# Quantised transformer block with grouped attention, output projection and gated feed-forward

A Trainium2 kernel in raw Bass, and a series of changes to it. Each change is traced through the code, then its result is given.

The kernel normalises four blocks of 512 tokens and rounds them to an 8-bit float grid. It then runs eight groups of self- and cross-attention heads, an output projection and a gated feed-forward layer. Each group's weights arrive in four chunks of 128 rows that take turns in the two halves of `w_raw`. A chunk is centred and scaled in place and then split into a high and a low bf16 part in `wide`: the Scalar engine copies the high part and the Vector engine subtracts to get the low one. The engines run separate instruction streams, and counting semaphores such as `w_step`, `w_scaled`, `w_hi_done`, `w_ready` and `ln_z` order every hand-over. Some semaphores start with a credit, as `dve.sem_inc(w_ready, W_FREE)` does, so that the first loads need not wait.

## The inputs

The reference program's inputs, by name, type and shape:

~~~text
x: float32 [4, 512, 512]
ctx_2048: float32 [4, 512, 512]
L0_xattn_ln_w: float32 [512]
L0_xattn_ln_b: float32 [512]
L0_xattn_wq: float32 [2048, 512]
L0_xattn_wq_scale: float32 []
L0_xattn_q_in_scale: float32 [512]
L0_xattn_wqx: float32 [2048, 512]
L0_xattn_wqx_scale: float32 []
L0_xattn_qx_in_scale: float32 [512]
L0_xattn_wk: float32 [1024, 512]
L0_xattn_wk_scale: float32 []
L0_xattn_k_in_scale: float32 [512]
L0_xattn_wv: float32 [1024, 512]
L0_xattn_wv_scale: float32 []
L0_xattn_v_in_scale: float32 [512]
L0_xattn_w_kv_x: float32 [2048, 512]
L0_xattn_qln_w: float32 [128]
L0_xattn_qln_b: float32 [128]
L0_xattn_kln_w: float32 [128]
L0_xattn_kln_b: float32 [128]
L0_xattn_qxln_w: float32 [128]
L0_xattn_qxln_b: float32 [128]
L0_xattn_kxln_w: float32 [128]
L0_xattn_kxln_b: float32 [128]
L0_xattn_wproj: float32 [512, 4096]
L0_xattn_proj_w_scale: float32 []
L0_xattn_proj_in_scale: float32 []
L0_xattn_proj_smooth: float32 [4096]
L0_ffn_wq_gate: int32 [1408, 512]
L0_ffn_s_gate: float32 [1408]
L0_ffn_wq_up: int32 [1408, 512]
L0_ffn_s_up: float32 [1408]
L0_ffn_wq_down: int32 [512, 1408]
L0_ffn_s_down: float32 [512]
~~~

## The kernel

This version passes the check below. Parts that the changes do not touch are left out, as marked.

~~~python
import itertools
from contextlib import ExitStack
import numpy as np
import concourse.bass as bass
from concourse import mybir
F32 = mybir.dt.float32
BF16 = mybir.dt.bfloat16
I16 = mybir.dt.int16
I32 = mybir.dt.int32
ALU = mybir.AluOpType
ACT = mybir.ActivationFunctionType
AX_X = mybir.AxisListType.X
P = 128
B, T, DM = 4, 512, 512
NTOK = B * T
G, D = 8, 128
HPG = 2
NH = G * HPG
CH = DM // P
TT = T // P
HID = 1408
HC = HID // P
SETS = 4
GW = 8 * D
WP_HALF = 2 * NH // 2
HEADS = 2 * HPG
UNITS = HEADS * TT
TILES = 2 * TT
EPS = 1e-5
FP8_MAX = 448.0
ZERO_POINT = 128.0
EXPONENT = 0x7F80
MIN_BINADE = 2.0 ** -6
KEEP4 = 24.0
MAX_BINADE = 256.0
PP_BUFS = 4
PT_BUFS = 4
FREE = 1
W_FREE = 2
QUANT_STEPS = 4
WP_CASTS, FFN_CASTS = 4, 5
COLS = {}
# ... lines 43 to 46 left out
NCOLS = sum(n for _, n in COLS.values())
def block_kernel(nc, x, ctx_t, w_group, w_proj, w_ffn, cols, s_down, out):
# ... lines 49 to 52 left out
    heads_dram = nc.dram_tensor("quantised_heads", (B, G, P, HEADS * T), BF16, kind="Internal").ap()
    packed = nc.dram_tensor("packed_weights", (P, (G * HEADS + HC) * DM + CH * 2 * HID), BF16, kind="Internal").ap()
    smooth_dram = nc.dram_tensor("inverse_smooth", (G, HEADS * D), F32, kind="Internal").ap()
    stack = ExitStack()
    with stack:
        def sb(name, shape, dt):
            return stack.enter_context(nc.sbuf_tensor(name, shape, dt))
        def psum(name):
            return stack.enter_context(nc.psum_tensor(name, [P, 512], F32))
        def sem(name):
            return stack.enter_context(nc.semaphore(name))
# ... lines 64 to 76 left out
        centre = sb("centre", [P, 8], F32)
        minus_half = sb("minus_half", [P, TT], F32)
        stats = sb("stats", [P, TT, 6], F32)
        moments = sb("moments", [P, TT, 2], F32)
        spread = sb("spread", [P, TT], F32)
        neg_mean = sb("neg_mean", [P, TT], F32)
        rstd = sb("rstd", [P, TT], F32)
        shift = sb("shift", [P, TT], F32)
        w_sum = sb("w_sum", [P, 8], F32)
        w_mean = sb("w_mean", [P, 8], F32)
        w_shift = sb("w_shift", [P, 2 * 8], F32)
        wcentre = sb("wcentre", [P, CH * 8], F32)
        neg_max = sb("neg_max", [P, 4], F32)
        r_sum = sb("r_sum", [P, 4], F32)
        sq_sum = sb("sq_sum", [P, 2, 4], F32)
        head_rstd = sb("head_rstd", [P, 2, 4], F32)
        warm = sb("warm", [P, 1], F32)
        class Carve:
            def __init__(self, region):
                self.region, self.at = region, 0
            def __call__(self, shape, dt):
                n = int(np.prod(shape)) * (2 if dt in (F32, I32) else 1)
                v = self.region[:, self.at:self.at + n]
                self.at += n
                if dt != BF16:
                    v = v.bitcast(dt)
                if len(shape) == 1:
                    return v
                names = "abcde"[:len(shape)]
                return v.rearrange(f"p ({' '.join(names)}) -> p {' '.join(names)}",
                                   **{k: s for k, s in zip(names[1:], shape[1:])})
        def c_(name, i=0, n=1):
            at = COLS[name][0] + i
            return col[:, at:at + n]
        RB = (SETS + 2) * CH * T
        PART, PAR = CH * GW, 2 * CH * GW
# ... lines 113 to 118 left out
        W_FIRST = B * RB
        def w_par(par, at, n):
            start = W_FIRST + PAR + at
            return wide[:, bass.ds(start - par * PAR, n)]
        def home(at):
            carve = Carve(wide)
            carve.at = at
            return carve
# ... lines 127 to 139 left out
        def ctx_in(b):
            return ctx_raw[:] if b < 2 else x_in[:, b % 2]
        def wp_rows(r, n):
            half, at = divmod(r, WP_HALF)
            return (wp_high if half else wp_low)[:, at:at + n]
# ... lines 145 to 180 left out
        IN_BANKS = [*ps_o, ps_y]
        ps_up = ps_o
        EARLY_BANKS = [*ps_pj, ps_qt]
        OUT_BANKS = [*EARLY_BANKS, ps_s[1]]
        START_BANKS = [*ps_pj, *ps_s]
        def raw(c):
            return w_raw[:, bass.ds((c % 2) * GW, GW)]
        waited_act = sem("waited_act")
        waited_dve = sem("waited_dve")
        waited_sp = sem("waited_sp")
        smooth_in = sem("smooth_in")
        smooth_inverted = sem("smooth_inverted")
        smooth_out = sem("smooth_out")
        cols_in = sem("cols_in")
        ident_zero = sem("ident_zero")
        ones_set = sem("ones_set")
        const_ready = sem("const_ready")
        scales_ready = sem("scales_ready")
        wcentre_set = sem("wcentre_set")
        first_x = [sem(f"first_x{tt}") for tt in range(TT)]
        x_loaded = [sem(f"x_loaded{i}") for i in range(2)]
        ctx_loaded = sem("ctx_loaded")
        ctx_hi_done = sem("ctx_hi_done")
        ctx_lo_done = sem("ctx_lo_done")
        ln_step = sem("ln_step")
        ln_var = sem("ln_var")
        ln_pow = sem("ln_pow")
        ln_rstd = sem("ln_rstd")
        ln_z = sem("ln_z")
        zt_done = sem("zt_done")
        in_scaled = sem("in_scaled")
        quant_step = sem("quant_step")
        xq_done = sem("xq_done")
        w_loaded = sem("w_loaded")
        w_half = [sem(f"w_half{i}") for i in range(2)]
        w_step = sem("w_step")
        w_scaled = sem("w_scaled")
        w_hi_done = sem("w_hi_done")
        w_ready = sem("w_ready")
        proj_done = sem("proj_done")
        sq_done = sem("sq_done")
        vhi_done = sem("vhi_done")
        vlo_done = sem("vlo_done")
        red_done = sem("red_done")
        rstd_done = sem("rstd_done")
        qn_done = sem("qn_done")
        qt_done = sem("qt_done")
        full_done = sem("full_done")
        qklo_done = sem("qklo_done")
        s_done = sem("s_done")
# ... lines 231 to 269 left out
        LN_STEPS = 2 * TT
        ACT_FIRST = 2
        CTX_DIRECT = 2
        CTX_SLOTS = (2, 2, 3, 3, 4, 4, 5, 5)
        def ctx_pieces(b):
            return b + 1 if b < CTX_DIRECT else CTX_DIRECT + CH * (b - CTX_DIRECT + 1)
        GU_AT = G * HEADS * DM
        WD_AT = GU_AT + CH * 2 * HID
        WP_PIECES = G * HEADS // 2
        WD_PIECES = -(-HC // 2)
        WP_CUT = GU_AT // WP_CASTS
        FFN_CUT = -(-(CH * 2 * HID + HC * DM) // FFN_CASTS)
        SLOTS = B * UNITS
        GROUP_TILES = B * TILES
        GROUP_HEADS = B * HEADS
        MAX_LAG, EXP_LAG, LO_LAG, TURN_LAG = 1, 1, 1, 3
        PV_LAG, Y_LAG, HEAD_LAG, STORE_LAG = 5, 6, 10, 12
        SQ_LAG, VAR_LAG, QN_LAG = 1, 1, 2
        QT_SLOTS = (10, 12, 14)
        QK_LAG, FULL_LAG, REST_LAG = 0, 1, 3
        QUANT_LAG, QUANT_END_LAG = 6, 9
        SCALE_CUTS = (0, 1, 4, 5, 7)
        FIRST_PREP = {"sums": (2, 10, 22, 31), "scale0": (6, 14, 26, 38), "scale1": (6, 14, 26, 38),
                      "scale2": (7, 15, 27, 39), "scale3": (7, 15, 27, 39), "hi0": (9, 17, 32, 41),
                      "hi1": (9, 17, 32, 41), "lo": (11, 19, 35, 43)}
        PREP = {"sums": 3, "scale0": 6, "scale1": 7, "scale2": 10, "scale3": 11, "hi0": 12, "hi1": 13, "lo": 15}
        PREP_BASE = (-20, -4, 12, 28)
        EARLY_LOADS, HALF_STEP = 2, 2
        LOAD_BASE = (-32, -16, 0, 16)
        FIRST_LOADS = {CH + 2: 16, CH + 3: 24, 2 * CH: 40}
        SMOOTH_SLOT = 36
        UNIT_FREE = PV_LAG
        TAIL = 4 + STORE_LAG
        HEADS_FIRST, HEADS_PIECES = SLOTS - UNITS + 3, 2 * G
        CLIP_FIRST = HEADS_FIRST + 1
        OUT_FIRST = HEADS_FIRST + 2
        NEXT_HEADS, NEXT_CLIP = SLOTS + 3, SLOTS + 7
        SUM_SLOTS = (SLOTS + 6, SLOTS + 6, SLOTS + 8)
        NEXT_CUTS = (0, 22, 26, G * HEADS)
        EARLY_TILES, OUT_PAIR, DRAIN_STEP, THIRD_LAG = 3, HEADS // 2, 16, 4
        TAIL_SLOTS = [0, 1, 3, 4, 6, 7, 9, 10, 12, 13, 15, 16, 18, 19, 21, 22]
        TAIL_SLOTS += [24, 25, 27, 28, 30, 31, 33, 34, 36, 37, 39, 40, 42, 43, 45]
        TAIL_SLOTS += [SLOTS + 6 + n for n in range(WD_PIECES)]
        OFFSET_LAG = 6
        X_FIRST = WP_PIECES + CH * 2 * HID // GW
        X_DONE = X_FIRST + TT
# ... lines 316 to 325 left out
        def slots(last):
            return range(SLOTS + (TAIL if last else 0))
        def unit_at(slot, lag, first):
            u = slot - lag
            return [u] if u < SLOTS and (u >= 0 or not first) else []
        def head_at(slot, lag, first):
            u = slot - lag - (TT - 1)
            return [u // TT] if u % TT == 0 and u < SLOTS and (u >= 0 or not first) else []
        def tile_at(slot, lag, first, last):
            k, odd = divmod(slot - lag - 1, 2)
            n = GROUP_TILES - TILES if last else GROUP_TILES
            return [k] if not odd and k < n and (k >= 0 or not first) else []
        def turn_at(slot, lag, first, last):
            n = GROUP_TILES // TT - (2 if last else 0)
            at = [divmod(slot - lag - first_slot, 2 * TT) for first_slot in QT_SLOTS]
            return [(q, j) for j, (q, rest) in enumerate(at) if rest == 0 and q < n and (q >= 0 or not first)]
        def prep_at(g, slot, step):
            at = SLOTS * g + slot
            found = [CH + c for c in range(CH) if at == FIRST_PREP[step][c]]
            return found + [CH * t + c for t in range(2, G) for c in range(CH)
                            if at == SLOTS * (t - 1) + PREP_BASE[c] + PREP[step]]
        def load_at(n):
            return FIRST_LOADS.get(n, SLOTS * (n // CH - 1) + LOAD_BASE[n % CH])
        def tile_place(k):
            return (k // TILES + 1) % 2, k % TILES
        START_TURN = TT + 1
        def pieces_until(b):
            return CH + 2 * b
        def at_start(t):
            return isinstance(t, int) and t < TILES
        HEAD_OF_TURN = (2, 0, 1)
        GROUP_TURNS = 3 * GROUP_TILES // TT
        def quad_place(q):
            return (q // 2 + 1) % 2, q % 2
        def smooth_rows_of(group_index, head):
            return rsmooth[:, bass.ds((group_index % 2) * (HEADS * D) + head * D, D)]
        def tile_bank(i, t):
            return START_BANKS[i % len(START_BANKS)] if at_start(t) else ps_pj[i % 2]
# ... lines 364 to 384 left out
        def tail_waits(n):
            return [(tail_in[0], 16 * ((n + 1) // 2)), (tail_in[1], 16 * (n // 2))]
        block = stack.enter_context(nc.Block())
        @block.sync
        def _(sp):
            for first in (w_loaded, heads_stored, *out_stored):
                sp.sem_inc(first, 16 * FREE)
            sp.dma_start(col[:], cols).then_inc(cols_in, 16)
            def load_x(b):
                if b >= 2:
                    sp.wait_ge(ln_z, b - 1)
                sp.dma_start(x_in[:, b % 2], x_tiles[b]).then_inc(x_loaded[b % 2], 16)
            def load_weights(c):
                sp.wait_ge(w_loaded, 16 * (c + FREE))
                sp.wait_ge(w_ready, c - 1 + W_FREE)
                sp.dma_start(raw(c), wg_chunks[0, c]).then_inc(w_loaded, 16)
            def load_ctx(b):
                if 1 <= b < CTX_DIRECT:
                    sp.wait_ge(ctx_lo_done, b)
                if b >= CTX_DIRECT:
                    sp.wait_ge(ln_z, b + 1)
                    sp.wait_ge(ctx_loaded, 16 * b)
                sp.dma_start(ctx_in(b), ctx_chunks[:, :, b * T:(b + 1) * T]).then_inc(ctx_loaded, 16)
            for tt in range(TT):
                sp.dma_start(x_in[:, 0, tt], x_tiles[0][:, tt]).then_inc(first_x[tt], 16)
            load_weights(0)
            load_x(1)
            load_weights(1)
            load_ctx(0)
            sp.wait_ge(smooth_inverted, 1)
            sp.dma_start(smooth_dram.rearrange("g (q n) -> (g q) n", n=G * HEADS), inv_smooth[:]).then_inc(smooth_out, 16)
            load_x(2)
            load_weights(2)
            sp.wait_ge(smooth_out, 16)
            sp.dma_start(rsmooth[:, 0:HEADS * D], smooth_dram[0].partition_broadcast(P)).then_inc(smooth_in, 16)
            load_x(3)
            load_weights(3)
            for b in range(1, B):
                load_ctx(b)
            def load_half(n, half):
                if n > CH:
                    sp.wait_ge(w_half[half], 16 * (n - CH))
                sp.wait_ge(w_ready, n - 1 + W_FREE)
                at = slice(half * (GW // 2), (half + 1) * (GW // 2))
                sp.dma_start(raw(n)[:, at], wg_chunks[n // CH, n % CH][:, at]).then_inc(w_half[half], 16)
# ... lines 430 to 450 left out
            def load_next_heads(half):
                if half == 0:
                    sp.wait_ge(heads_stored, 16 * (GROUP_HEADS * (G - 1) + 2 * HEADS + FREE))
                for i in range(G // 2):
                    q = half * (G // 2) + i
                    sp.dma_start(early_heads[:, q], heads_dram[1, q].rearrange("p (h t) -> p h t", h=HEADS)[:, :, 0:P])\
                        .then_inc(early_in[q], 16)
            def group(g, first, last):
                for slot in slots(last):
                    for u in unit_at(slot, TURN_LAG, first):
                        sp.wait_ge(plo_done, SLOTS * g + u + 1)
                        sp.sem_inc(waited_sp, 1)
                        if not first or u >= PT_BUFS:
                            sp.wait_ge(pv_done, SLOTS * g + u - PT_BUFS + 1)
                            sp.sem_inc(waited_sp, 1)
                        sp.dma_start_transpose(pt[:, u % PT_BUFS], pp[:, u % PP_BUFS].rearrange("p h t -> p (h t)"))\
                            .then_inc(pt_landed[u % PT_BUFS], 16)
# ... lines 468 to 480 left out
                    for H in head_at(slot, HEAD_LAG, first):
                        sp.wait_ge(heads_done, GROUP_HEADS * g + H + 1)
                        sp.sem_inc(waited_sp, 1)
                        if not first or H >= HEADS:
                            sp.wait_ge(heads_stored, 16 * (GROUP_HEADS * g + H - HEADS + 1 + FREE))
                            sp.sem_inc(waited_sp, 1)
                        sp.dma_start_transpose(heads_t[:, H % HEADS].rearrange("p (q s) -> p q s", s=P), heads_n[:, H % 2])\
                            .then_inc(turned[H % 2], 16)
# ... lines 489 to 498 left out
            def store(b, tt):
                sp.wait_ge(out_ready, TT * b + tt + 1)
                dst = out_tiles[b, tt] if isinstance(b, int) else out_tiles[bass.ds(b, 1), tt].rearrange("o p d -> (o p) d")
                sp.dma_start(dst, y_out[:, tt % 2]).then_inc(out_stored[tt % 2], 16)
            sp.wait_ge(heads_stored, 16 * (GROUP_HEADS * G + FREE))
            with sp.Fori(1, B) as b:
# ... lines 505 to 507 left out
                sp.wait_ge(x1_done, TT * b)
                sp.dma_start(x_res[:], x_tiles[bass.ds(b, 1)].rearrange("o p t d -> (o p) t d")).then_inc(x_back, 16)
                for tt in range(TT):
                    store(b - 1, tt)
# ... lines 512 to 516 left out
        def _(pe):
            mm, tr = nc.tensor.matmul, nc.tensor.transpose
            pe.wait_ge(const_ready, 1)
            def turn_in(b, c):
                n = CH * b + c
                if c == 0:
                    pe.wait_ge(ln_z, b + 1)
                if n >= len(IN_BANKS):
                    pe.wait_ge(in_scaled, n + 1 - len(IN_BANKS))
                for tt in range(TT):
                    last = tr(IN_BANKS[n % len(IN_BANKS)][:, tt * P:(tt + 1) * P], z2[:, tt, c * P:(c + 1) * P], ident[:])
                last.then_inc(zt_done, 1)
# ... lines 529 to 531 left out
            def w_at(par, part, c, at, n):
                start = part * PART + c * GW + at
                return w_par(par, start, n)
            def project(b, i, half, par, t):
# ... lines 536 to 538 left out
                if half == 0 and at_start(t):
                    if t >= len(START_BANKS):
                        pe.wait_ge(qn_done, t + 1 - len(START_BANKS))
                elif half == 0:
                    pe.wait_ge(qn_done, t - 1)
# ... lines 544 to 559 left out
            def out_matmul(bank, tt, f):
                last = mm(bank[:], heads_in[:, f // HEADS, f % HEADS, tt * P:(tt + 1) * P], wp_rows(f, 1)[:, 0],
                          start=(f == 0), stop=(f == G * HEADS - 1))
                if f == G * HEADS - 1:
                    last.then_inc(pj_done, 1)
# ... lines 565 to 650 left out
            def out_projection(b, done=0):
                pe.wait_ge(clipped, HEADS_PIECES + b)
                for tt in range(done, TT):
                    if tt >= 2:
                        pe.wait_ge(x1_done, TT * b + tt - 1)
                    for f in range(G * HEADS):
                        out_matmul(ps_s[tt % 2], tt, f)
# ... lines 658 to 707 left out
                turn_z(b, 2)
                turn_z(b, 3)
                down(b - 1, 3, True)
                gate_up(b)
            feed_forward(1, 1)
            with pe.Fori(2, B) as b:
                feed_forward(b)
            for tt in range(TT):
                down(B - 1, tt, False)
        @block.scalar
        def _(act):
            a = nc.scalar.activation
            def weight_scale(c):
                act.wait_ge(w_step, 2 * (c + 1))
                for h in range(7):
                    head = raw(c)[:, h * D:(h + 1) * D]
                    at = 8 * (c % 2) + h
                    last = a(head, head, ACT.Identity, scale=wscale[:, 8 * c + h:8 * c + h + 1], bias=w_shift[:, at:at + 1])
                last.then_inc(w_scaled, 1)
            def weight_hi(par, c, count, half=None):
                act.wait_ge(w_scaled, count)
                act.sem_inc(waited_act, 1)
                at, end = (half * GW // 2, (half + 1) * GW // 2) if half is not None else (0, GW)
                done = a(w_par(par, c * GW + at, end - at), raw(c)[:, at:end], ACT.Copy)
                if half != 0:
                    done.then_inc(w_hi_done, 1)
            act.wait_ge(const_ready, 2)
            a(warm[:], minus_half[:, 0:1], ACT.Identity)
            act.wait_ge(scales_ready, 1)
            def scale_in(b, c):
                n = CH * b + c
                act.wait_ge(zt_done, n + 1)
                for s in range(SETS):
                    k = s * CH + c
                    last = a(xq[b][:, s, c], IN_BANKS[n % len(IN_BANKS)][:], ACT.Identity,
                             scale=ln_scale[:, k:k + 1], bias=ln_bias[:, k:k + 1])
                last.then_inc(in_scaled, 1)
            def normalise(b):
                act.wait_ge(ln_rstd, b + 1)
                act.wait_ge(zt_done, CH * b)
                for tt in range(TT):
                    last = a(z2[:, tt], x_in[:, b % 2, tt], ACT.Identity, scale=rstd[:, tt:tt + 1], bias=shift[:, tt:tt + 1])
                last.then_inc(ln_z, 1)
            def ctx_part(b):
                act.wait_ge(ctx_loaded, 16 * (b + 1))
                a(ctx_hi[b][:], ctx_in(b), ACT.Copy).then_inc(ctx_hi_done, 1)
            scale_in(0, 0)
            scale_in(0, 1)
            weight_hi(0, 0, 1)
            scale_in(0, 2)
            weight_hi(0, 1, 2)
            scale_in(0, 3)
            normalise(1)
            ctx_part(0)
            for c in range(CH):
                scale_in(1, c)
            weight_scale(2)
            weight_hi(0, 2, 3)
            normalise(2)
            scale_in(2, 0)
            weight_scale(3)
            weight_hi(0, 3, 4)
            for c in range(1, CH):
                scale_in(2, c)
            def squares(i, t):
                act.wait_ge(proj_done, t + 1)
                act.wait_ge(red_done, t)
                a(sq[:, :, 0:D], tile_bank(i, t)[:, 0:3 * D].rearrange("p (h d) -> p h d", h=3), ACT.Square).then_inc(sq_done, 1)
            def v_part(b, i, t):
                a(v_hi[:, b % 2, i // TT, i % TT, 0:D], tile_bank(i, t)[:, 3 * D:4 * D], ACT.Copy).then_inc(vhi_done, 1)
            def head_norm(i, t, turns):
                act.wait_ge(vlo_done, t + 1)
                act.wait_ge(rstd_done, t + 1)
                if not isinstance(t, int) or t >= TILES:
                    act.wait_ge(qt_done, turns)
                for h in range(3):
                    hs = slice(h * D, (h + 1) * D)
                    last = a(qn[:, i, hs], tile_bank(i, t)[:, hs], ACT.Copy, scale=head_rstd[:, i % 2, h:h + 1])
                last.then_inc(qn_done, 1)
            def qk_columns(q, j):
                cross = q % 2
                if j == 0:
                    return qscaled[:, 4 + cross:5 + cross], c_("kxln_b") if cross else c_("kln_b")
                return qscaled[:, 2 * cross:2 * cross + 1], qscaled[:, 2 * cross + 1:2 * cross + 2]
            def qk_high(q, j, n):
                act.wait_ge(qt_done, n + 1)
                b, cross = quad_place(q)
                w, bias = qk_columns(q, j)
                a(qk_hi[:, b, cross, HEAD_OF_TURN[j]], ps_qt[:], ACT.Identity, bias=bias, scale=w)
            def qk_whole(q, j, n):
                if not isinstance(n, int) or n >= 2:
                    act.wait_ge(qklo_done, n - 1)
                w, bias = qk_columns(q, j)
                a(qk_full[:, (q + j) % 2], ps_qt[:], ACT.Identity, bias=bias, scale=w).then_inc(full_done, 1)
            def qk_part(q, j, n):
                qk_high(q, j, n)
                qk_whole(q, j, n)
# ... lines 805 to 821 left out
            ctx_part(3)
            act.wait_ge(xq_done, pieces_until(B - 1))
            act.wait_ge(ctx_lo_done, CTX_DIRECT)
            def group(g, first, last):
                for slot in slots(last):
# ... lines 827 to 833 left out
                    for half in range(2):
                        for n in prep_at(g, slot, f"hi{half}"):
                            if n == CH and half == 0:
                                act.wait_ge(ctx_lo_done, ctx_pieces(2))
                            weight_hi(n // CH % 2, n % CH, n + 1, half)
                    for u in unit_at(slot, EXP_LAG, first):
                        act.wait_ge(max_done, SLOTS * g + u + 1)
                        if not first or u >= 2:
                            act.wait_ge(plo_done, SLOTS * g + u - 1)
                        a(p_exp[:, u % 2], ps_s[u % 2][:], ACT.Exp, bias=neg_max[:, u % 4:u % 4 + 1])
                        if not first or u >= PP_BUFS:
                            act.wait_ge(pt_landed[u % PT_BUFS], 16 * SLOTS // PT_BUFS * g + 16 * (u // PT_BUFS))
                        a(pp[:, u % PP_BUFS, 0], ps_s[u % 2][:], ACT.Exp, bias=neg_max[:, u % 4:u % 4 + 1])\
                            .then_inc(exp_done, 1)
# ... lines 848 to 853 left out
            def finish(b):
                for tt in range(TT):
                    act.wait_ge(z3t_done, TT * b + tt + 1)
                    a(zt_hi[:, :, tt * P:(tt + 1) * P], ps_zt[tt % 2].rearrange("p (c t) -> p c t", c=CH), ACT.Copy)\
                        .then_inc(zthi_done, 1)
                def h_part(m):
                    act.wait_ge(hid_done, HC * b + m + 1)
                    a(h_hi[:, m], hid[:, m % 2], ACT.Copy).then_inc(hhi_done, 1)
                for m in range(HC):
                    act.wait_ge(gate_done, HC * b + m + 1)
                    if m >= 2:
                        act.wait_ge(hid_done, HC * b + m - 1)
                    a(silu[:, m % 2], ps_pj[m % 2][:], ACT.Silu, scale=c_("s_gate", m)).then_inc(silu_done, 1)
                    if m >= 1:
# ... lines 868 to 872 left out
        def _(pool):
            nc.gpsimd.memset(ident[:], 0.0).then_inc(ident_zero, 1)
            pool.wait_ge(ident_zero, 1)
            nc.gpsimd.affine_select(out=ident[:], in_=ident[:], compare_op=ALU.not_equal, fill=1.0, base=0,
                                    pattern=[[-1, P]], channel_multiplier=1).then_inc(const_ready, 1)
            nc.gpsimd.memset(minus_half[:], -0.5).then_inc(const_ready, 1)
            tt_ = nc.gpsimd.tensor_tensor
            def power(n):
                pool.wait_ge(ln_var, n + 1)
                return tt_(rstd[:], spread[:], minus_half[:, 0:TT], ALU.pow)
            def cast(n):
# ... lines 884 to 890 left out
                nc.gpsimd.dma_start(dst, src).then_inc(cast_out[n], 16)
            pool.wait_ge(const_ready, 2)
            power(0).then_inc(ln_rstd, 1)
            for b in range(1, B):
# ... lines 895 to 902 left out
            def head_power(i, t):
                pool.wait_ge(red_done, t + 1)
                tt_(head_rstd[:, i % 2, 0:3], sq_sum[:, i % 2, 0:3], minus_half[:, 0:3], ALU.pow).then_inc(rstd_done, 1)
            def qk_rest(q, j, n):
                pool.wait_ge(full_done, n + 1)
                b, cross = quad_place(q)
                h = HEAD_OF_TURN[j]
                tt_(qk_lo[:, b, cross, h], qk_full[:, (q + j) % 2], qk_hi[:, b, cross, h], ALU.subtract)\
                    .then_inc(qklo_done, 1)
# ... lines 912 to 926 left out
                        head_power(tile_place(k)[1], GROUP_TILES * g + TILES + k)
            for g in range(G):
                group(g, g == 0, g == G - 1)
            with pool.Fori(0, B) as b:
                power(B + b).then_inc(ln_rstd, 1)
                for m in range(HC):
                    pool.wait_ge(hhi_done, HC * b + m + 1)
                    tt_(h_lo[:, m], hid[:, m % 2], h_hi[:, m], ALU.subtract).then_inc(hlo_done, 1)
        @block.vector
        def _(dve):
            v = nc.vector
            dve.sem_inc(w_ready, W_FREE)
            dve.sem_inc(y_done, UNIT_FREE)
            v.memset(v_hi[:, :, :, :, D:D + 2].rearrange("p a b c n -> p (a b c) n"), 1.0)
            v.memset(centre[:], 1.0 / D).then_inc(ones_set, 1)
            dve.wait_ge(ones_set, 1)
            dve.wait_ge(cols_in, 16)
            v.reciprocal(rscale, c_("in_scale", 0, SETS * CH)).then_inc(ones_set, 1)
            v.reciprocal(inv_smooth[:], c_("smooth", 0, G * HEADS)).then_inc(smooth_inverted, 1)
            v.tensor_tensor(pscale[:], c_("proj_in"), c_("proj_w"), ALU.mult)
            for k, (name, factor) in enumerate((("qln_w", 1.0), ("qln_b", D ** -0.5), ("qxln_w", 1.0), ("qxln_b", D ** -0.5),
                                                ("kln_w", D ** 0.5), ("kxln_w", D ** 0.5))):
                v.tensor_scalar(qscaled[:, k:k + 1], c_(name), factor, None, ALU.mult)
            v.memset(w_sum[:], 0.0)
            v.memset(centre[:, 3:4], 0.0)
            v.memset(centre[:, 7:8], 0.0)
            v.memset(sq[:, :, D:D + 2], D * EPS)
            v.memset(wscale[:], 1.0).then_inc(ones_set, 1)
            dve.wait_ge(ones_set, 3)
            for s in range(SETS):
                sets = slice(s * CH, (s + 1) * CH)
                v.tensor_tensor(ln_scale[:, sets], c_("ln_w", 0, CH), rscale[:, sets], ALU.mult)
                v.tensor_tensor(ln_bias[:, sets], c_("ln_b", 0, CH), rscale[:, sets], ALU.mult)
            for k, s in ((0, 0), (1, 0), (2, 2), (3, 3), (4, 1), (5, 1)):
                last = v.tensor_scalar(wscale[:].rearrange("p (c k) -> p c k", k=8)[:, :, k], c_("in_scale", s * CH, CH),
                                       c_("w_scale", s), None, ALU.mult)
            last.then_inc(scales_ready, 1)
            dve.wait_ge(scales_ready, 1)
            for c in range(ACT_FIRST, CH):
                v.scalar_tensor_tensor(wcentre[:, 8 * c:8 * c + 8], wscale[:, 8 * c:8 * c + 8], -1.0, centre[:],
                                       ALU.mult, ALU.mult).then_inc(wcentre_set, 1)
            def weight_sums(c, count):
                if count <= CH:
                    dve.wait_ge(w_loaded, 16 * (count + FREE))
                else:
                    for loaded in w_half:
                        dve.wait_ge(loaded, 16 * (count - CH))
                v.tensor_reduce(w_sum[:].rearrange("p (s k) -> p s k", s=2)[:, :, 0:3],
                                raw(c).rearrange("p (s k d) -> p s k d", s=2, k=4)[:, :, 0:3], AX_X, ALU.add).then_inc(w_step, 1)
                dve.wait_ge(w_step, 2 * count - 1)
                v.tensor_tensor(w_mean[:], w_sum[:], centre[:], ALU.mult).then_inc(w_step, 1)
            def weight_scale(c, piece, count):
                if piece == 0:
                    dve.wait_ge(w_step, 2 * count)
                for k in range(SCALE_CUTS[piece], SCALE_CUTS[piece + 1]):
                    head = raw(c)[:, k * D:(k + 1) * D]
                    last = v.tensor_scalar(head, head, w_mean[:, k:k + 1], wscale[:, 8 * c + k:8 * c + k + 1],
                                           ALU.subtract, ALU.mult)
                if piece == len(SCALE_CUTS) - 2:
                    last.then_inc(w_scaled, 1)
            def weight_lo(par, c, count):
                dve.wait_ge(w_hi_done, count)
                hi = w_par(par, c * GW, GW)
                lo = w_par(par, c * GW + PART, GW)
                v.tensor_tensor(lo, raw(c), hi, ALU.subtract).then_inc(w_ready, 1)
            def ln_stats(src):
                for tt in range(TT):
                    v.bn_stats(stats[:, tt], src(tt)).then_inc(ln_step, 1)
            def ln_moments(n):
                dve.wait_ge(ln_step, LN_STEPS * n + TT)
                dve.sem_inc(waited_dve, 1)
                for tt in range(TT):
                    v.bn_aggr(moments[:, tt], stats[:, tt]).then_inc(ln_step, 1)
                dve.wait_ge(ln_step, LN_STEPS * (n + 1))
            def ln_variance(n):
                v.tensor_scalar(spread[:], moments[:, :, 1], EPS, None, ALU.add).then_inc(ln_var, 1)
            def ln_twice_variance(n):
                if n >= 1:
                    dve.wait_ge(ln_rstd, n)
                v.tensor_scalar(neg_mean[:], moments[:, :, 0], -1.0, None, ALU.mult)
                v.tensor_scalar(spread[:], moments[:, :, 1], 1.0 + EPS, EPS * EPS, ALU.mult, ALU.add).then_inc(ln_var, 1)
            def ln_apply(n, src, dst):
                dve.wait_ge(ln_rstd, n + 1)
                for tt in range(TT):
                    last = v.tensor_scalar(dst[:, tt], src(tt), moments[:, tt, 0:1], rstd[:, tt:tt + 1],
                                           ALU.subtract, ALU.mult)
                last.then_inc(ln_z, 1)
            def layer_norm(n, src, dst):
                ln_stats(src)
                ln_moments(n)
                ln_variance(n)
                ln_apply(n, src, dst)
            def quantise(n, b, c, wide_by, between=None):
                val = xq[b][:, :, c:c + wide_by]
                magnitude = mag[:, 0:SETS * wide_by * T].rearrange("p (s c t) -> p s c t", s=SETS, c=wide_by)
                dve.wait_ge(in_scaled, CH * b + c + wide_by)
                v.tensor_scalar(val, val, FP8_MAX, -FP8_MAX, ALU.min, ALU.max).then_inc(quant_step, 1)
                dve.wait_ge(quant_step, QUANT_STEPS * n + 1)
                v.tensor_scalar(magnitude.bitcast(I16), val.bitcast(I16), EXPONENT, None, ALU.bitwise_and)\
                    .then_inc(quant_step, 1)
                dve.wait_ge(quant_step, QUANT_STEPS * n + 2)
                v.tensor_scalar(magnitude, magnitude, MIN_BINADE, KEEP4, ALU.max, ALU.mult).then_inc(quant_step, 1)
                if between is not None:
                    evacuate(between)
                dve.wait_ge(quant_step, QUANT_STEPS * n + 3)
                v.tensor_tensor(val, val, magnitude, ALU.add).then_inc(quant_step, 1)
                dve.wait_ge(quant_step, QUANT_STEPS * (n + 1))
                v.tensor_tensor(val, val, magnitude, ALU.subtract).then_inc(xq_done, 1)
            def x_at(b):
                return lambda tt: x_in[:, b % 2, tt]
            def start_norm(b):
                if b == 0:
                    for tt in range(TT):
                        dve.wait_ge(first_x[tt], 16)
                        v.bn_stats(stats[:, tt], x_at(0)(tt)).then_inc(ln_step, 1)
                else:
                    dve.wait_ge(x_loaded[b % 2], 16 * ((b + 1) // 2))
                    ln_stats(x_at(b))
                ln_moments(b)
                ln_twice_variance(b)
            def ctx_rest(b):
                dve.wait_ge(ctx_hi_done, b + 1)
                v.tensor_tensor(ctx_lo[b][:], ctx_in(b), ctx_hi[b][:], ALU.subtract).then_inc(ctx_lo_done, 1)
            def ctx_piece(b, c):
                dve.wait_ge(ctx_hi_done, b + 1)
                v.tensor_tensor(ctx_lo[b][:, c], ctx_in(b)[:, c], ctx_hi[b][:, c], ALU.subtract).then_inc(ctx_lo_done, 1)
            def head_squares(i, t):
                dve.wait_ge(sq_done, t + 1)
                v.tensor_reduce(sq_sum[:, i % 2, 0:3], sq[:, :, 0:D + 1], AX_X, ALU.add)\
                    .then_inc(red_done, 1)
            def v_rest(b, i, t):
                dve.wait_ge(vhi_done, t + 1)
                v.tensor_tensor(v_lo[:, b % 2, i // TT, i % TT], tile_bank(i, t)[:, 3 * D:4 * D],
                                v_hi[:, b % 2, i // TT, i % TT, 0:D], ALU.subtract).then_inc(vlo_done, 1)
            def evacuate(i):
                head_squares(i, i)
                v_rest(0, i, i)
            def weight_shifts(c):
                dve.wait_ge(w_loaded, 16 * (c + 1 + FREE))
                dve.wait_ge(w_step, 2 * c)
                v.tensor_reduce(w_sum[:].rearrange("p (s k) -> p s k", s=2)[:, :, 0:3],
                                raw(c).rearrange("p (s k d) -> p s k d", s=2, k=4)[:, :, 0:3], AX_X, ALU.add).then_inc(w_step, 1)
                dve.wait_ge(w_step, 2 * c + 1)
                dve.wait_ge(wcentre_set, CH - ACT_FIRST)
                v.tensor_tensor(w_shift[:, 8 * (c % 2):8 * (c % 2) + 8], w_sum[:], wcentre[:, 8 * c:8 * c + 8], ALU.mult)\
                    .then_inc(w_step, 1)
            def weights_centred(c):
                weight_sums(c, c + 1)
                for piece in range(len(SCALE_CUTS) - 1):
                    weight_scale(c, piece, c + 1)
            start_norm(0)
            weight_sums(0, 1)
            ln_apply(0, x_at(0), z2)
            for piece in range(len(SCALE_CUTS) - 1):
                weight_scale(0, piece, 1)
            weights_centred(1)
            quantise(0, 0, 0, 1)
            start_norm(1)
            weight_lo(0, 0, 1)
            quantise(1, 0, 1, 1)
            weight_lo(0, 1, 2)
            quantise(2, 0, 2, 1)
            weight_shifts(2)
            start_norm(2)
            quantise(3, 0, 3, 1)
            weight_shifts(3)
            ctx_rest(0)
            weight_lo(0, 2, 3)
# ... lines 1095 to 1107 left out
            def clip(view):
                v.tensor_scalar(view, view, FP8_MAX, -FP8_MAX, ALU.min, ALU.max).then_inc(clipped, 1)
            def clip_piece(p):
                dve.wait_ge(heads_piece[p % 2], 16 * (p // 2 + 1))
                h = p % 2 * OUT_PAIR
                clip(heads_in[:, p // 2, h:h + OUT_PAIR].rearrange("p h t -> p (h t)"))
            def take_offset(n):
                for landed, count in tail_waits(n + 1):
                    dve.wait_ge(landed, count)
                view = tail_piece(n)[1]
                v.tensor_scalar(view, view, -ZERO_POINT, None, ALU.add).then_inc(offset_done, 1)
            def clip_heads(b):
                dve.wait_ge(heads_back, 16 * b)
                clip(heads_in.rearrange("p g h t -> p (g h t)"))
            def x1_at(b, tt):
                if isinstance(b, int):
                    at = (b % 2) * TT * DM + tt * DM
                    return x1[:, at:at + DM]
                return x1[:, bass.ds((b % 2) * (TT * DM) + tt * DM, DM)]
            def first_sum(tt):
# ... lines 1128 to 1133 left out
                dve.wait_ge(x1_done, tt + 1)
                v.bn_stats(stats[:, tt], x1_at(0, tt)).then_inc(ln_step, 1)
            def first_norm():
                ln_moments(B)
                ln_variance(B)
                dve.wait_ge(ln_rstd, B + 1)
                for tt in range(TT):
                    v.tensor_scalar(z3[:, tt], x1_at(0, tt), moments[:, tt, 0:1], rstd[:, tt:tt + 1],
                                    ALU.subtract, ALU.mult).then_inc(first_z, 1)
            def group(g, first, last):
                for slot in slots(last):
# ... lines 1145 to 1151 left out
                    for u in unit_at(slot, Y_LAG, first):
                        H, qt = u // TT, u % TT
                        dve.wait_ge(rsum_done, SLOTS * g + u + 1)
                        if u % SLOTS == 0:
                            dve.wait_ge(smooth_in, 16 * (g + u // SLOTS + 1))
                        dve.sem_inc(waited_dve, 1)
                        v.scalar_tensor_tensor(y[:, H % 2, qt * D:(qt + 1) * D], ps_o[u % 2][:, 0:D],
                                               r_sum[:, u % 4:u % 4 + 1],
# ... lines 1160 to 1203 left out
            def residual(b, banks):
# ... lines 1205 to 1209 left out
                dve.wait_ge(x1_done, TT * (b + 1))
                dve.sem_inc(waited_dve, 1)
                layer_norm(B + b, lambda tt: x1_at(b, tt), z3)
            def output(b, tt):
                dve.wait_ge(down_done, TT * b + tt + 1)
                v.tensor_tensor(scaled[:, tt % 2], ps_s[tt % 2][:], sdown[:], ALU.mult).then_inc(scaled_done, 1)
                dve.wait_ge(scaled_done, TT * b + tt + 1)
                dve.wait_ge(out_stored[tt % 2], 16 * (TT // 2 * b + tt // 2 + FREE))
                v.tensor_tensor(y_out[:, tt % 2], scaled[:, tt % 2], x1_at(b, tt), ALU.add).then_inc(out_ready, 1)
            def z_rest(b, tt):
                dve.wait_ge(zthi_done, TT * b + tt + 1)
                dst = slice(tt * P, (tt + 1) * P)
                v.tensor_tensor(zt_lo[:, :, dst], ps_zt[tt % 2].rearrange("p (c t) -> p c t", c=CH), zt_hi[:, :, dst],
                                ALU.subtract).then_inc(ztlo_done, 1)
# ... lines 1224 to 1259 left out
def kernel(**inputs):
# ... lines 1261 to 1265 left out
    def per_group(w, n):
        return w.reshape(G, n, DM).transpose(0, 2, 1)
# ... lines 1268 to 1273 left out
    def column(v):
        return np.broadcast_to(v.reshape(1, 1), (P, 1))
    def by_partition(w):
        return w.reshape(-1, P, w.shape[1]).transpose(1, 0, 2)
    def chunked(v):
        return v.reshape(-1, P).T
# ... lines 1280 to 1299 left out
    args = [nc.dram_tensor(n, v.shape, mybir.dt.from_np(v.dtype), kind="ExternalInput").ap() for n, v in arrays.items()]
    out = nc.dram_tensor("out", (NTOK, DM), F32, kind="ExternalOutput").ap()
# ... lines 1302 to 1305 left out
~~~

## The check

Each version is built for the chip and then run in the instruction-level simulator with its race detector on. The run must end, and the outputs must be finite and agree with the reference within bounds. A version can fail by a data race (a PSUM bank conflict among them), a semaphore race, a deadlock, NaN or inf, wrong values, a read of memory that it has not written, or a refusal by the build. The simulator fills memory that was never written with NaN and refuses most reads of bytes that still belong to an earlier tile.

## Change 1, to the kernel above

~~~diff
--- before.py
+++ after.py
@@ -90,7 +90,6 @@
         r_sum = sb("r_sum", [P, 4], F32)
         sq_sum = sb("sq_sum", [P, 2, 4], F32)
         head_rstd = sb("head_rstd", [P, 2, 4], F32)
-        warm = sb("warm", [P, 1], F32)
         class Carve:
             def __init__(self, region):
                 self.region, self.at = region, 0
@@ -731,8 +730,6 @@
                 done = a(w_par(par, c * GW + at, end - at), raw(c)[:, at:end], ACT.Copy)
                 if half != 0:
                     done.then_inc(w_hi_done, 1)
-            act.wait_ge(const_ready, 2)
-            a(warm[:], minus_half[:, 0:1], ACT.Identity)
             act.wait_ge(scales_ready, 1)
             def scale_in(b, c):
                 n = CH * b + c
@@ -751,6 +748,7 @@
             def ctx_part(b):
                 act.wait_ge(ctx_loaded, 16 * (b + 1))
                 a(ctx_hi[b][:], ctx_in(b), ACT.Copy).then_inc(ctx_hi_done, 1)
+            weight_scale(0)
             scale_in(0, 0)
             scale_in(0, 1)
             weight_hi(0, 0, 1)
@@ -962,7 +960,7 @@
                                        c_("w_scale", s), None, ALU.mult)
             last.then_inc(scales_ready, 1)
             dve.wait_ge(scales_ready, 1)
-            for c in range(ACT_FIRST, CH):
+            for c in (0, *range(ACT_FIRST, CH)):
                 v.scalar_tensor_tensor(wcentre[:, 8 * c:8 * c + 8], wscale[:, 8 * c:8 * c + 8], -1.0, centre[:],
                                        ALU.mult, ALU.mult).then_inc(wcentre_set, 1)
             def weight_sums(c, count):
@@ -1067,7 +1065,7 @@
                 v.tensor_reduce(w_sum[:].rearrange("p (s k) -> p s k", s=2)[:, :, 0:3],
                                 raw(c).rearrange("p (s k d) -> p s k d", s=2, k=4)[:, :, 0:3], AX_X, ALU.add).then_inc(w_step, 1)
                 dve.wait_ge(w_step, 2 * c + 1)
-                dve.wait_ge(wcentre_set, CH - ACT_FIRST)
+                dve.wait_ge(wcentre_set, CH - ACT_FIRST + 1)
                 v.tensor_tensor(w_shift[:, 8 * (c % 2):8 * (c % 2) + 8], w_sum[:], wcentre[:, 8 * c:8 * c + 8], ALU.mult)\
                     .then_inc(w_step, 1)
             def weights_centred(c):
@@ -1075,10 +1073,9 @@
                 for piece in range(len(SCALE_CUTS) - 1):
                     weight_scale(c, piece, c + 1)
             start_norm(0)
-            weight_sums(0, 1)
+            weight_shifts(0)
             ln_apply(0, x_at(0), z2)
-            for piece in range(len(SCALE_CUTS) - 1):
-                weight_scale(0, piece, 1)
+            dve.wait_ge(w_step, 2)
             weights_centred(1)
             quantise(0, 0, 0, 1)
             start_norm(1)
~~~

The change moves chunk 0's scaling to the Scalar engine, using `weight_shifts(0)` and a `wcentre` entry for chunk 0, and removes the `warm` activation. Two things are to be checked: whether `w_scaled` at 1 in `weight_hi(0, 0, 1)` can only mean that chunk 0 is scaled, and whether `wcentre_set` at `CH - ACT_FIRST + 1` covers each `wcentre` slice that `weight_shifts` reads.

On the Scalar queue `weight_scale(0)` rewrites `raw(0)` with seven activations, the last of which adds 1 to `w_scaled`; two `scale_in` calls and `weight_hi(0, 0, 1)` follow. On the Vector queue `weights_centred(1)` also adds 1, for chunk 1. It waits for `w_loaded` at 48 and for `w_step` at 3 and 4, behind the `ln_rstd` wait of `ln_apply` and the new wait for `w_step` at 2; the Vector engine itself raises `w_step`, the Pool engine `ln_rstd` and the DMA `w_loaded`. None of these waits depends on the Scalar engine finishing chunk 0.

Either increment can therefore be the one that takes `w_scaled` to 1, and the wait in `weight_hi(0, 0, 1)` cannot tell them apart. Standing behind `weight_scale(0)` in the same queue does not mend this: the check counts a semaphore race as a failure of its own, and two unordered increments can meet this one wait. This is a semaphore race on `w_scaled`.

The other place is in order. The `wcentre` loop runs for chunks 0, 2 and 3, giving three increments, and `CH - ACT_FIRST + 1` is 3, so all three slices are covered.

Verdict: it fails with a semaphore race.

Result: the version failed with a semaphore race.

~~~text
SemaphoreRace: Activation (I-22139) waits for semaphore $134 w_scaled >= 1, which can be met by Activation (I-22127) (incremented it to 1) and also by DVE (I-30499) (incremented it to 2): on hardware the wait may pass after either.
~~~

## Change 2, to the kernel above

This one passes the check and is taken as given; later changes start from it.

~~~diff
--- before.py
+++ after.py
@@ -962,7 +962,7 @@
                                        c_("w_scale", s), None, ALU.mult)
             last.then_inc(scales_ready, 1)
             dve.wait_ge(scales_ready, 1)
-            for c in range(ACT_FIRST, CH):
+            for c in (0, *range(ACT_FIRST, CH)):
                 v.scalar_tensor_tensor(wcentre[:, 8 * c:8 * c + 8], wscale[:, 8 * c:8 * c + 8], -1.0, centre[:],
                                        ALU.mult, ALU.mult).then_inc(wcentre_set, 1)
             def weight_sums(c, count):
~~~

## Change 3, on top of change 2

~~~diff
--- before.py
+++ after.py
@@ -90,7 +90,6 @@
         r_sum = sb("r_sum", [P, 4], F32)
         sq_sum = sb("sq_sum", [P, 2, 4], F32)
         head_rstd = sb("head_rstd", [P, 2, 4], F32)
-        warm = sb("warm", [P, 1], F32)
         class Carve:
             def __init__(self, region):
                 self.region, self.at = region, 0
@@ -215,6 +214,7 @@
         w_half = [sem(f"w_half{i}") for i in range(2)]
         w_step = sem("w_step")
         w_scaled = sem("w_scaled")
+        first_scaled = sem("first_scaled")
         w_hi_done = sem("w_hi_done")
         w_ready = sem("w_ready")
         proj_done = sem("proj_done")
@@ -717,13 +717,13 @@
         @block.scalar
         def _(act):
             a = nc.scalar.activation
-            def weight_scale(c):
+            def weight_scale(c, scaled=w_scaled):
                 act.wait_ge(w_step, 2 * (c + 1))
                 for h in range(7):
                     head = raw(c)[:, h * D:(h + 1) * D]
                     at = 8 * (c % 2) + h
                     last = a(head, head, ACT.Identity, scale=wscale[:, 8 * c + h:8 * c + h + 1], bias=w_shift[:, at:at + 1])
-                last.then_inc(w_scaled, 1)
+                last.then_inc(scaled, 1)
             def weight_hi(par, c, count, half=None):
                 act.wait_ge(w_scaled, count)
                 act.sem_inc(waited_act, 1)
@@ -731,8 +731,6 @@
                 done = a(w_par(par, c * GW + at, end - at), raw(c)[:, at:end], ACT.Copy)
                 if half != 0:
                     done.then_inc(w_hi_done, 1)
-            act.wait_ge(const_ready, 2)
-            a(warm[:], minus_half[:, 0:1], ACT.Identity)
             act.wait_ge(scales_ready, 1)
             def scale_in(b, c):
                 n = CH * b + c
@@ -751,8 +749,10 @@
             def ctx_part(b):
                 act.wait_ge(ctx_loaded, 16 * (b + 1))
                 a(ctx_hi[b][:], ctx_in(b), ACT.Copy).then_inc(ctx_hi_done, 1)
+            weight_scale(0, first_scaled)
             scale_in(0, 0)
             scale_in(0, 1)
+            act.wait_ge(first_scaled, 1)
             weight_hi(0, 0, 1)
             scale_in(0, 2)
             weight_hi(0, 1, 2)
@@ -936,6 +936,7 @@
         def _(dve):
             v = nc.vector
             dve.sem_inc(w_ready, W_FREE)
+            dve.sem_inc(w_scaled, 1)
             dve.sem_inc(y_done, UNIT_FREE)
             v.memset(v_hi[:, :, :, :, D:D + 2].rearrange("p a b c n -> p (a b c) n"), 1.0)
             v.memset(centre[:], 1.0 / D).then_inc(ones_set, 1)
~~~

The change adds `weight_scale(0, first_scaled)` on the Scalar engine, adds 1 to `w_scaled` at the Vector engine's start, and drops the `warm` activation. Two things are to be checked: whether `raw(0)` is scaled exactly once, with its accesses from both engines ordered, and whether `w_shift[:, 0:8]` holds chunk 0's shifts before the Scalar engine reads it.

The Vector engine still calls `weight_sums(0, 1)` and then the four pieces of `weight_scale(0, piece, 1)`, which rewrite `raw(0)` in place. The Scalar engine's new `weight_scale(0, first_scaled)` rewrites the same seven heads. Both wait for `w_step` at 2 and neither waits for the other, so chunk 0 is scaled twice with no order between the engines.

`weight_sums` puts its result in `w_mean`; `w_shift` is written by `weight_shifts`, whose first call is `weight_shifts(2)`. That call stands behind `quantise(2, 0, 2, 1)`, which waits for `in_scaled` at 3. Those increments come from `scale_in`, queued on the Scalar engine after `weight_scale(0, first_scaled)`. So when the first activation takes `bias=w_shift[:, at:at + 1]` with `at` 0, the column has not been written, and the read is of uninitialised memory.

This read is met before the clash over `raw(0)`. `w_step` at 2 frees the Scalar engine at once, while the Vector queue still has the `ln_rstd` wait and four instructions of `ln_apply(0, x_at(0), z2)` ahead of its first in-place write.

Verdict: it reads memory that it has not written, or goes out of bounds.

Result: the version read memory that it had not written, or went out of bounds.

~~~text
RuntimeError: Attempt to read data for sbuf tensor w_shift (id: 29) accessed memory that's uninitialized
~~~

## Change 4, on top of change 2

~~~diff
--- before.py
+++ after.py
@@ -215,6 +215,7 @@
         w_half = [sem(f"w_half{i}") for i in range(2)]
         w_step = sem("w_step")
         w_scaled = sem("w_scaled")
+        first_scaled = sem("first_scaled")
         w_hi_done = sem("w_hi_done")
         w_ready = sem("w_ready")
         proj_done = sem("proj_done")
@@ -717,13 +718,13 @@
         @block.scalar
         def _(act):
             a = nc.scalar.activation
-            def weight_scale(c):
+            def weight_scale(c, scaled=w_scaled):
                 act.wait_ge(w_step, 2 * (c + 1))
                 for h in range(7):
                     head = raw(c)[:, h * D:(h + 1) * D]
                     at = 8 * (c % 2) + h
                     last = a(head, head, ACT.Identity, scale=wscale[:, 8 * c + h:8 * c + h + 1], bias=w_shift[:, at:at + 1])
-                last.then_inc(w_scaled, 1)
+                last.then_inc(scaled, 1)
             def weight_hi(par, c, count, half=None):
                 act.wait_ge(w_scaled, count)
                 act.sem_inc(waited_act, 1)
@@ -731,8 +732,6 @@
                 done = a(w_par(par, c * GW + at, end - at), raw(c)[:, at:end], ACT.Copy)
                 if half != 0:
                     done.then_inc(w_hi_done, 1)
-            act.wait_ge(const_ready, 2)
-            a(warm[:], minus_half[:, 0:1], ACT.Identity)
             act.wait_ge(scales_ready, 1)
             def scale_in(b, c):
                 n = CH * b + c
@@ -751,8 +750,10 @@
             def ctx_part(b):
                 act.wait_ge(ctx_loaded, 16 * (b + 1))
                 a(ctx_hi[b][:], ctx_in(b), ACT.Copy).then_inc(ctx_hi_done, 1)
+            weight_scale(0, first_scaled)
             scale_in(0, 0)
             scale_in(0, 1)
+            act.wait_ge(first_scaled, 1)
             weight_hi(0, 0, 1)
             scale_in(0, 2)
             weight_hi(0, 1, 2)
@@ -936,6 +937,7 @@
         def _(dve):
             v = nc.vector
             dve.sem_inc(w_ready, W_FREE)
+            dve.sem_inc(w_scaled, 1)
             dve.sem_inc(y_done, UNIT_FREE)
             v.memset(v_hi[:, :, :, :, D:D + 2].rearrange("p a b c n -> p (a b c) n"), 1.0)
             v.memset(centre[:], 1.0 / D).then_inc(ones_set, 1)
@@ -1067,7 +1069,7 @@
                 v.tensor_reduce(w_sum[:].rearrange("p (s k) -> p s k", s=2)[:, :, 0:3],
                                 raw(c).rearrange("p (s k d) -> p s k d", s=2, k=4)[:, :, 0:3], AX_X, ALU.add).then_inc(w_step, 1)
                 dve.wait_ge(w_step, 2 * c + 1)
-                dve.wait_ge(wcentre_set, CH - ACT_FIRST)
+                dve.wait_ge(wcentre_set, CH - ACT_FIRST + 1)
                 v.tensor_tensor(w_shift[:, 8 * (c % 2):8 * (c % 2) + 8], w_sum[:], wcentre[:, 8 * c:8 * c + 8], ALU.mult)\
                     .then_inc(w_step, 1)
             def weights_centred(c):
@@ -1075,10 +1077,9 @@
                 for piece in range(len(SCALE_CUTS) - 1):
                     weight_scale(c, piece, c + 1)
             start_norm(0)
-            weight_sums(0, 1)
+            weight_shifts(0)
             ln_apply(0, x_at(0), z2)
-            for piece in range(len(SCALE_CUTS) - 1):
-                weight_scale(0, piece, 1)
+            dve.wait_ge(w_step, 2)
             weights_centred(1)
             quantise(0, 0, 0, 1)
             start_norm(1)
~~~

The change moves chunk 0's scaling to the Scalar engine, signalled by `first_scaled`, adds 1 to `w_scaled` at the Vector engine's start, and drops the `warm` activation. Two things are to be checked: whether each `weight_hi` count on `w_scaled`, with `first_scaled` for chunk 0, means that its chunk is scaled, and whether `w_sum`, `w_shift` and `wcentre` are ordered between writes and reads.

`w_scaled` now gets the opening 1, then chunk 1 from the Vector engine (2) and chunks 2 and 3 from the Scalar engine (3, 4). `weight_hi(0, 1, 2)` waits for 2 and stands ahead of `weight_scale(2)` in the Scalar queue, and `weight_hi(0, 2, 3)` ahead of `weight_scale(3)`, so the counts cannot swap. For chunk 0 count 1 says nothing, but `act.wait_ge(first_scaled, 1)` follows the last of its seven activations. Each copy reads a scaled chunk, and four chunks still end at 4.

`weight_shifts(0)` raises `w_step` to 1 with its reduce and to 2 with the multiply that reads `w_sum`. `dve.wait_ge(w_step, 2)` holds chunk 1's reduce until that read is done; `weight_shifts(2)` waits for 4 and `weight_shifts(3)` for 6. The Scalar engine reads `w_shift[:, 0:8]` after `w_step` at 2. `weight_shifts(2)` overwrites it behind `weight_lo(0, 0, 1)`, whose `w_hi_done` needs `first_scaled`. `wcentre` has three writes, and each multiply waits for 3.

The dropped activation was the Scalar engine's reader of `minus_half`; `scales_ready` still covers `wscale`.

Verdict: it passes the check.

Result: the version passed the check.
